# A change to a kernel

A Trainium2 kernel in raw Bass. Each change is traced through the code before it is run; then its result is given, and at the end why.

## The inputs

From the reference program:

~~~python
kernel_name = 'mk_conv_attn_hybrid_d4_conv_nchw96_3a7fa9'
~~~

The reference program's inputs, by name, type and shape:

~~~text
x: float32 [64, 96, 28, 28]
L0_conv_r_w1: float32 [24, 96]
L0_conv_r_b1: float32 [24]
L0_conv_r_w2: float32 [4, 24]
L0_conv_r_b2: float32 [4]
L0_conv_exp_w: float32 [576, 96]
L0_conv_bn1_g: float32 [576]
L0_conv_bn1_b: float32 [576]
L0_conv_bn1_m: float32 [576]
L0_conv_bn1_v: float32 [576]
L0_conv_dw_w: float32 [4, 576, 5, 5]
L0_conv_bn2_g: float32 [576]
L0_conv_bn2_b: float32 [576]
L0_conv_bn2_m: float32 [576]
L0_conv_bn2_v: float32 [576]
L0_conv_se_w1: float32 [24, 576]
L0_conv_se_b1: float32 [24]
L0_conv_se_w2: float32 [576, 24]
L0_conv_se_b2: float32 [576]
L0_conv_pw_w: float32 [4, 96, 576]
L0_conv_bn3_g: float32 [96]
L0_conv_bn3_b: float32 [96]
L0_conv_bn3_m: float32 [96]
L0_conv_bn3_v: float32 [96]
L1_conv_W_in: float32 [96, 384]
L1_conv_b_in: float32 [384]
L1_conv_w_dw: float32 [192, 1, 3, 3]
L1_conv_b_dw: float32 [192]
L1_conv_A_log: float32 [768, 16]
L1_conv_Dp: float32 [768]
L1_conv_W_x: float32 [768, 38]
L1_conv_W_delta: float32 [6, 768]
L1_conv_b_delta: float32 [768]
L1_conv_ln_g: float32 [192]
L1_conv_ln_b: float32 [192]
L1_conv_W_out: float32 [192, 96]
L2_attn_w1: float32 [192, 96]
L2_attn_bn1_gamma: float32 [192]
L2_attn_bn1_beta: float32 [192]
L2_attn_bn1_mean: float32 [192]
L2_attn_bn1_var: float32 [192]
L2_attn_r: float32 [192, 192]
L2_attn_i: float32 [192, 192]
L2_attn_rb: float32 [192]
L2_attn_ib: float32 [192]
L2_attn_w2: float32 [96, 192]
L2_attn_bn2_gamma: float32 [96]
L2_attn_bn2_beta: float32 [96]
L2_attn_bn2_mean: float32 [96]
L2_attn_bn2_var: float32 [96]
L2_ffn_W1: float32 [384, 96]
L2_ffn_b1: float32 [384]
L2_ffn_W2: float32 [96, 384]
L2_ffn_b2: float32 [96]
L3_attn_Wqkv: float32 [96, 288]
L3_attn_bqkv: float32 [288]
L3_attn_Wff: float32 [96, 96]
L3_attn_bff: float32 [96]
L3_ffn_W1: float32 [384, 96]
L3_ffn_b1: float32 [384]
L3_ffn_W2: float32 [96, 384]
L3_ffn_b2: float32 [96]
~~~

## The kernel

This version passes the check below. Parts that the changes do not touch are left out, as marked.

~~~python
import concourse.bass as bass
from concourse import mybir
from contextlib import ExitStack
F32 = mybir.dt.float32
F16 = mybir.dt.float16
F8 = mybir.dt.float8e5
ALU = mybir.AluOpType
ACT = mybir.ActivationFunctionType
C = 96
HW = 28
L = HW * HW
HALF = L // 2
E = 4
HID = 6 * C
T0 = 6
G = 4
GC = C // G
KT = 5
KP = KT * GC
TAPS = T0 * KT * G
M0 = HID // 64
RHID = 24
D2 = 192
NS = 16
S3 = D2 // 64
IMAGES = M0 + S3
DR = 6
NK = 6
DECAYS = 2
PRODS = 2
STATES = 4
BSLOTS = 4
SLOTS = 2
PAIRS = [(s, m, r) for s in range(S3) for m in range(NS // 2) for r in range(2)]
NP = len(PAIRS)
NU = 2 * NP
TURNS = NP // 2
GROUP = NP // S3
HH = 192
FT = 99
FQ = 4
FN = FQ * FT
HFF = 384
PW = 32
PIX = PW * PW
HROWS = 14 * PW
SETUP_LINKS = 51
LEAD_LINKS = 4
TAIL_LINKS = 2
DVE_LINKS = LEAD_LINKS + TAIL_LINKS
TK = 112
NT = L // TK
class Signal:
    def __init__(self, sem, per, first=0):
        self.sem, self.per, self.first = sem, per, first
    def at(self, i, count=None):
        return i * self.per + self.first + (self.per if count is None else count)
def later(i):
    return not (isinstance(i, int) and i == 0)
END = 1000
LOG_EXP = "natural_log_exp_and_others"
MIXER_AT, FFN_AT, ATTN_AT = 12, (58, 84), 70
def slot(k):
    return 2 * k - 0.9
NEAR = 2
SECOND = 1.2
CONVS = (("expand", 0), ("expand", 1), ("expand", 2), ("expand", 3), ("conv", 0, 0), ("conv", 0, 1), ("conv", 1, 0), ("expand", 4), ("conv", 1, 1),
         ("conv", 2, 0), ("expand", 5), ("conv", 2, 1), ("expand", 6), ("conv", 3, 0), ("expand", 7), ("conv", 3, 1), ("expand", 8),
         ("conv", 4, 0), ("conv", 4, 1), ("conv", 5, 0), ("conv", 5, 1))
CONV_SLOTS = (1, 2, 3, 4, 6, 7, 9, 10, 11, 13, 14, 15, 16, 17, 18, 19, 20, 21, 23, 24, 26)
HEAD = {name: slot(k) for name, k in zip(CONVS, CONV_SLOTS)}
HEAD.update({("hidden",): 53.1, ("gate",): 55.1, ("point", 0): 58.1, ("point", 1): 60.3, ("group",): 63.1,
             ("proj", 0): 67.1, ("proj", 1): 69.1, ("proj", 2): 71.1, ("conv3", 0): 73.1, ("conv3", 1): 75.1, ("conv3", 2): 77.1,
             ("dbl",): 81.1, ("delta", 0, 0): 84.3, ("delta", 0, 1): 85.1, ("delta", 1, 0): 87.1, ("delta", 1, 1): 89.1,
             ("mix", 0): 91.1, ("mix", 1): 93.1})
FAR = {("delta", m, h): slot(k) + SECOND * h for m, k in ((2, 8), (3, 12), (4, 22), (5, 25)) for h in range(2)}
AT = {**HEAD, **FAR}
READ_AT = {name: at + (2.4 if name[0] in ("conv", "conv3", "mix") else 1.8) for name, at in HEAD.items()}
READ_AT.update({("hidden",): 54.5, ("gate",): 56.5, ("dbl",): 83.9, ("delta", 0, 0): 86.0, ("delta", 0, 1): 87.0, ("delta", 1, 0): 89.0, ("delta", 1, 1): 91.0})
READ_AT.update({("delta", m, h): AT["delta", m, 0] + (1.4, 1.8)[h] for m in range(NEAR, NK) for h in range(2)})
LOG_AT = {0: (87.6, 88.6, 91.0), 1: (91.6, 92.6, 94.0)}
LOG_AT.update({m: (AT["delta", m, 0] + 3.4, AT["delta", m, 0] + 5.4, AT["delta", m, 0] + 6.9) for m in range(NEAR, NK)})
KERNEL_AT = ((3, 5), (7, 9), (17, 19), (25, 27), (33, 35), (41, 43))
def in_order(places):
    return {name: n for n, name in enumerate(sorted(places, key=places.get))}
FIRST, LOOP, LAST = 0, 1, 2
ORDER = [in_order({("first mix", 0): -2.0, ("first mix", 1): -1.0, **HEAD}), in_order(AT), in_order(FAR)]
def rounds_before(span):
    stage, p = span
    return 0 if stage == FIRST else len(ORDER[FIRST]) + p * len(ORDER[LOOP])
def bank(span, *name):
    return rounds_before(span) + ORDER[span[0]][name] + 1
def go_on(steps, at):
    while steps and min(s.at for s in steps) <= at:
        min(steps, key=lambda s: s.at).next()
class Beside:
    def __init__(self, steps):
        self.steps, self.at = steps, -END
        self.next()
    def next(self):
        self.at = next(self.steps, END + 1)
class Chain:
    def __init__(self, eng, sem, per):
        self.eng, self.sem, self.per, self.at, self.base = eng, sem, per, 0, 0
    def link(self, ins, alone=None):
        self.at += 1
        ins.then_inc(self.sem, 1)
        value = self.base + self.at
        self.eng.wait_ge(self.sem, value)
        if alone is not None:
            alone()
def build(nc, NB, A):
    ctx = ExitStack()
    with ctx:
        def sb(name, shape, dt=F32):
            return ctx.enter_context(nc.sbuf_tensor(name, shape, dt))
        def ps(name, cols):
            return ctx.enter_context(nc.psum_tensor(name, [128, cols], F32))
        def sig(name, per=1, first=0):
            return Signal(ctx.enter_context(nc.semaphore(name)), per, first)
        Y = ps("scan_sum", 512)
        S = ps("state_sum", 1024)
        DP = ps("decay_even", 1024)
        TT = ps("pair", 1024)
        P = ps("bank", 512)
        T = [TT[:, 0:512], TT[:, 512:1024]]
# ... lines 127 to 232 left out
        bc_dram = nc.dram_tensor("bc_rows", [NB, 1 + 2 * NS, L], F32).ap()
        x1_dram = nc.dram_tensor("x1_kept", [NB, C, L], F32).ap()
        hid_dram = nc.dram_tensor("expanded_images", [HID, PIX], F32).ap()
        xx_dram = nc.dram_tensor("conv_in_images", [D2, PIX], F32).ap()
# ... lines 237 to 253 left out
        even_r, odd_r = sig("even_decay", NP), sig("odd_decay", NP)
        drive_r, state_r, folded, prod_r, summed = (sig("drive_ready", NU), sig("state_ready", NU), sig("states_folded", NP),
                                                    sig("prod_ready", NP), sig("summed", NP))
        y_r, xs_r = sig("y_ready", S3), sig("xn_again")
# ... lines 258 to 276 left out
        def param(dst, src):
            loads.append((dst, src))
        def bc(ap, p):
            return ap.partition_broadcast(p)
# ... lines 281 to 305 left out
        PARAMS = 16 * len(loads)
        xg = A["x"].rearrange("b c l -> c b l")
        PG = min(4, NB)
# ... lines 309 to 314 left out
        def decay_of(j):
            return decay[:, j // 2 % DECAYS, :] if j % 2 else DP[:, 0:L]
        def u_of(m):
            return xc[m // 2][:, :] if m % 2 == 0 else xc[m // 2][:, ::-1]
        def rows_in(t, h):
            return rep_in[t % 2][h], 16 * KT * (t // 2 + 1)
        def rows3_in(s):
            return rep3_in[s % 2], 96 * (s // 2 + 1)
        def image_out(c):
            return image_st[c % 2], 32 * (c // 2 + 1)
        def sample_of(t, i):
            return t[i, :, :] if isinstance(i, int) else t[bass.ds(i, 1), :, :].rearrange("b c l -> (b c) l")
        @block.sync
        def _(sp):
            def alone():
                sp.sem_inc(sp_go.sem, 1)
# ... lines 331 to 344 left out
            def load_x(i):
                src = sample_of(A["x"], i)
                if later(i):
                    sp.wait_ge(x1_st.sem, x1_st.at(i, 0))
                sp.dma_start(xin[:, :], src).then_inc(x_in.sem, 16)
            def load_x1(i):
                src = sample_of(x1_dram, i)
                if later(i):
                    sp.wait_ge(x2_r.sem, x2_r.at(i, 0))
                else:
                    sp.wait_ge(x1_st.sem, x1_st.at(0))
                sp.dma_start(x1[:, :], src).then_inc(x1_in.sem, 16)
            def row(i, n, p):
                t = bc_dram[i, 1 + n, :] if isinstance(i, int) else bc_dram[bass.ds(i, 1), 1 + n, :].rearrange("b l -> (b l)")
                return t.partition_broadcast(p)
            def load_b(b, src):
                sp.dma_start(Bb[:, b % BSLOTS, :], src).then_inc(b_ld[b % BSLOTS].sem, 16)
            def pair_rows(i, q):
                return [row(i, NS + 2 * (q % (NS // 2)) + e, 64) for e in range(2)]
            def load_c(q, pair):
                for e, src in enumerate(pair):
                    sp.dma_start(Cb[64 * e:64 * e + 64, q % SLOTS, :], src).then_inc(c_ld[q % SLOTS].sem, 16)
            def inputs(i, ahead):
                yield 0.0
                if ahead:
                    load_x(i + 1)
                yield 20.0
                load_x1(i)
            def b_rows(i, ahead):
                for b in range(BSLOTS, 2 * TURNS + (BSLOTS if ahead else 0)):
                    q, e = divmod(b - BSLOTS, 2)
                    yield 4 * q + 1.9 + 0.8 * e
                    src = row(i if b < 2 * TURNS else i + 1, b % NS, 128)
                    if b == 2 * TURNS:
                        sp.wait_ge(bc_st.sem, bc_st.at(i + 1))
                        alone()
                    sp.wait_ge(drive_r.sem, drive_r.at(i, 4 * q + 2 + e + 1))
                    load_b(b, src)
            def c_rows(i, ahead):
                for q in range(1, TURNS + (1 if ahead else 0)):
                    yield 4 * q - 2.4 if q > 1 else 2.0
                    pair = pair_rows(i if q < TURNS else i + 1, q)
                    if q > 1:
                        sp.wait_ge(prod_r.sem, prod_r.at(i, 2 * q - 2))
                    elif later(i):
                        sp.wait_ge(prod_r.sem, prod_r.at(i, 0))
                    load_c(q, pair)
            def images(i, span):
                for c in range(IMAGES):
                    name = ("expand", c) if c < M0 else ("proj", c - M0)
                    t, row0 = (hid_dram, 64 * c) if c < M0 else (xx_dram, 64 * (c - M0))
                    yield READ_AT[name] + 0.5
                    sp.wait_ge(bank_read.sem, bank(span, *name))
                    for h in range(2):
                        sp.dma_start(t[row0:row0 + 64, 2 * PW + HROWS * h:2 * PW + HROWS * h + HROWS],
                                     image[64 * h:64 * h + 64, c % 2, :]).then_inc(image_st[c % 2].sem, 16)
            def shifted(i, span, h):
                for t in range(T0):
# ... lines 403 to 407 left out
                    for c in range(first, last + 1):
                        stored, count = image_out(c)
                        sp.wait_ge(stored.sem, stored.at(i, count))
                        alone()
                    if t == 0 and not later(i):
                        sp.wait_ge(s_border.sem, 16 * 2 * IMAGES)
                    loaded, _ = rows_in(t, h)
# ... lines 415 to 417 left out
            def shifted3(i, span):
                for s in range(S3):
                    yield max(READ_AT["proj", s] + 2.0, AT["conv3", s - 2] + 1.6 if s >= 2 else 0.0)
                    sp.wait_ge(bank_filled.sem, bank(span, "conv", T0 - 1, s) if s < 2 else bank(span, "conv3", s - 2))
                    alone()
                    stored, count = image_out(M0 + s)
                    sp.wait_ge(stored.sem, stored.at(i, count))
                    loaded, _ = rows3_in(s)
                    for h in range(2):
                        for dy in range(3):
                            src = xx_dram[64 * s:64 * s + 64, PW * (14 * h + 1 + dy):PW * (14 * h + 1 + dy) + HROWS].rearrange("(g c) l -> c g l", g=2)
                            sp.dma_start(rep[32 * dy:32 * dy + 32, s % 2, 2 * h:2 * h + 2, :], src).then_inc(loaded.sem, 16)
            def experts(span):
                yield AT["point", 1] + 3.0
                sp.wait_ge(bank_filled.sem, bank(span, "point", 1))
                sp.dma_start(pww, A["pww"]).then_inc(stack_in.sem, 16)
                yield AT["proj", 2] + 2.0
                sp.wait_ge(bank_filled.sem, bank(span, "proj", 2))
                sp.dma_start(dww, A["dww"]).then_inc(stack_in.sem, 16)
            def lead(i, span):
                return [Beside(images(i, span)), Beside(shifted(i, span, 0)), Beside(shifted(i, span, 1)), Beside(shifted3(i, span)),
                        Beside(experts(span))]
            def period(i, ahead):
                loaders = [Beside(inputs(i, ahead)), Beside(b_rows(i, ahead)), Beside(c_rows(i, ahead))]
                go_on(loaders + (lead(i + 1, (LOOP, i)) if ahead else []), END)
            def store(i):
                sp.wait_ge(o_r.sem, o_r.at(i))
                sp.dma_start(sample_of(A["out"], i), t2[:, :]).then_inc(out_st.sem, 16)
            sp.wait_ge(s_prep.sem, 2)
            load_x(0)
            go_on(lead(0, (FIRST, 0)), END)
            sp.wait_ge(bc_st.sem, bc_st.at(0))
            for b in range(BSLOTS):
# ... lines 451 to 461 left out
        def _(pe):
            def alone():
                pe.sem_inc(pe_go.sem, 1)
            def mm(out, lhsT, rhs, start=True, stop=True):
                return pe.matmul(out, lhsT, rhs, start=start, stop=stop)
# ... lines 467 to 473 left out
            def half(t, h):
                return t[:, h * HALF:(h + 1) * HALF]
            def expand(i, span, c):
                yield AT["expand", c]
                pe.wait_ge(bank_read.sem, bank(span, "expand", c) - 1)
                if c == 0:
                    pe.wait_ge(x_in.sem, x_in.at(i))
                for h in range(2):
                    last = mm(P[64 * h:64 * h + 64, 0:HALF], expT[:, 64 * c:64 * c + 64], half(xin, h))
                last.then_inc(bank_filled.sem, 1)
            def conv(i, span, t, h):
                for dx, wait in enumerate((0.0, 0.3, 0.6, 1.2, 1.5)):
                    yield AT["conv", t, h] + wait
                    if dx == 0:
                        pe.wait_ge(bank_read.sem, bank(span, "conv", t, h) - 1)
                        loaded, count = rows_in(t, h)
                        pe.wait_ge(loaded.sem, loaded.at(i, count))
                        pe.wait_ge(taps_r.sem, taps_r.at(i, 2 * t + 2))
                    for g in range(G):
                        src = rep[0:KP, h, g, :].rearrange("p (y x) -> p y x", x=PW)[:, :, dx:dx + HW]
                        last = mm(P[32 * g:32 * g + 32, 0:HALF], taps[:, t % 2, G * dx + g, :], src, start=dx == 0, stop=dx == KT - 1)
                last.then_inc(bank_filled.sem, 1)
# ... lines 496 to 535 left out
            def pre(i, span):
# ... lines 537 to 565 left out
                last.then_inc(bank_filled.sem, 1)
                yield from steps(i, span, 0, NEAR)
            def steps(i, span, first, end):
                for m in range(first, end):
                    for h in range(2):
                        yield AT["delta", m, h]
                        pe.wait_ge(bank_read.sem, bank(span, "delta", m, h) - 1)
                        mm(P[:, 0:HALF], wdl[64 * h:64 * h + DR, m, :], dbl[64 * h:64 * h + DR, :]).then_inc(bank_filled.sem, 1)
            def scan(i, *between):
                for p in range(NP):
                    pe.wait_ge(state_r.sem, state_r.at(i, 2 * p + 2))
                    if p >= 1 or later(i):
                        pe.wait_ge(prod_r.sem, prod_r.at(i, p))
                    for h in range(2):
                        for e in range(2):
                            j = 2 * p + e
                            last = mm(S[64 * e:64 * e + 64, 512 * h:512 * h + HALF], fold[:, :], half(state[:, j % STATES, :], h))
                    last.then_inc(folded.sem, 1)
                    go_on(between, 2 * p + 2)
                    if p >= 1:
                        summation(i, p - 1)
                    elif later(i):
                        summation(i - 1, NP - 1)
                    go_on(between, 2 * p + 3)
                go_on(between, END)
            def summation(i, p):
                s, m, r = PAIRS[p]
                if p % GROUP == 0:
                    if s >= 1 or later(i):
                        pe.wait_ge(y_r.sem, y_r.at(i, s))
                    pe.wait_ge(xc_in.sem, xc_in.at(i))
# ... lines 597 to 603 left out
            def over_channels(out, t):
                for b in range(S3):
                    last = mm(out[:, 0:HALF], mean192[:, :], t[b], start=b == 0, stop=b == S3 - 1)
                return last
            def gate(i, b):
                for h in range(2):
                    last = mm(T[1][64 * h:64 * h + 64, 0:HALF], winz[:, b, :], xs[:, h * HALF:(h + 1) * HALF])
                last.then_inc(z_mm1.sem, 1)
# ... lines 612 to 642 left out
            def norm(i, at, n, read, counts):
                yield at
                for h in range(2):
                    pe.wait_ge(read.sem, read.at(i, counts[h]))
                    mm(T[h][0:C, 0:HALF], less96[:, :], t2[:, h * HALF:(h + 1) * HALF]).then_inc(lm.sem, 1)
                yield at + 2
                for h in range(2):
                    pe.wait_ge(lq.sem, lq.at(i, 2 * n + h + 1))
                    mm(T[h][0:C, 0:HALF], mean96[:, :], w[1][0:C, h * HALF:(h + 1) * HALF]).then_inc(lv.sem, 1)
# ... lines 652 to 737 left out
                    yield ATTN_AT + 13
                    pe.wait_ge(sm_r.sem, sm_r.at(i, 5))
                    mm(T[h][0:C, 0:HALF], zz[:, :], xa[:, h * HALF:(h + 1) * HALF], stop=False)
                    mm(T[h][0:C, 0:HALF], ident[0:C, 0:C], t2[:, h * HALF:(h + 1) * HALF], start=False).then_inc(a_mm.sem, 1)
            def tail(i):
                yield from post(i)
                yield from mixer(i)
                yield from ffn(i, 0, FFN_AT[0])
                yield from attention(i)
                yield from ffn(i, 1, FFN_AT[1])
            def lead(i, span):
                yield from head(i, span)
                yield from pre(i, span)
            def ahead(i, span):
                return Beside(lead(i, span)), Beside(mix(i + 1, span))
            go_on([Beside(mix(0, (FIRST, 0), True))], END)
            go_on(list(ahead(0, (FIRST, 0))), END)
            scan(0, Beside(steps(0, (LOOP, 0), NEAR, NK)), *ahead(1, (LOOP, 0)))
            with pe.Fori(1, NB - 1) as i:
                scan(i, Beside(tail(i - 1)), Beside(steps(i, (LOOP, i), NEAR, NK)), *ahead(i + 1, (LOOP, i)))
            scan(NB - 1, Beside(tail(NB - 2)), Beside(steps(NB - 1, (LAST, NB - 1), NEAR, NK)))
            summation(NB - 1, NP - 1)
            go_on([Beside(tail(NB - 1))], END)
        def two(t, rows=128):
            return t.rearrange("p (h c) -> p h c", h=2)
        def banks(t, rows=128):
            return t[0:rows, :].rearrange("p (h c) -> p h c", h=2)[:, :, 0:HALF]
        @block.scalar
        def _(act):
            chain = Chain(act, act_s.sem, 1)
            table = [None]
            def exponentials():
                if table[0] != LOG_EXP:
                    act.preload_act_table_set(LOG_EXP)
                table[0] = LOG_EXP
            def ac(out, in_, f, bias=0.0, scale=1.0, **more):
                if f in (ACT.Silu, ACT.Sigmoid, ACT.Sqrt):
                    table[0] = f
                return act.activation(out, in_, f, bias=bias, scale=scale, **more)
            act.wait_ge(s_par.sem, PARAMS)
            act.wait_ge(s_const.sem, 1)
            ac(bn1[:, 3, :], bn1[:, 3, :], ACT.Sqrt, bias=eps[:, 0:1])
            ac(bn2[:, 3, :], bn2[:, 3, :], ACT.Sqrt, bias=eps[:, 0:1])
            ac(bn3[:, 3, :], bn3[:, 3, :], ACT.Sqrt, bias=eps[0:C, 0:1])
            ac(bn5[:, 3, :], bn5[:, 3, :], ACT.Sqrt, bias=eps[0:C, 1:2])
            ac(bnr[:, 3, :], bnr[:, 3, :], ACT.Sqrt, bias=eps[0:C + 1, 1:2])
            ac(alog[:, :, :], alog[:, :, :], ACT.Exp).then_inc(s_prea.sem, 1)
            act.wait_ge(s_prep.sem, 1)
            ac(hdn, P[0:RHID, 0:NB], ACT.Relu, bias=rb1[:, :], scale=1.0 / L).then_inc(s_prea.sem, 1)
            act.wait_ge(s_setup.sem, 2)
            ac(le, lg, ACT.Exp).then_inc(s_prea.sem, 1)
            act.wait_ge(s_setup.sem, 3)
            act.wait_ge(s_cpool.sem, 1)
            def inside(c):
                return image[:, c % 2, :].rearrange("p (y x) -> p y x", x=PW)[:, :, 2:2 + HW]
            def rows_of(t):
                return t[:, 0:HALF].rearrange("p (y x) -> p y x", x=HW)
            def stored(i, c):
                last, count = image_out(c)
                if c >= 2 or later(i):
                    act.wait_ge(last.sem, last.at(i, count - 32))
            def expanded(i, span, c):
                yield READ_AT["expand", c]
                act.wait_ge(bank_filled.sem, bank(span, "expand", c))
                stored(i, c)
                ac(inside(c), rows_of(P), ACT.Silu, bias=bn1[:, 1, c:c + 1], scale=bn1[:, 0, c:c + 1]).then_inc(bank_read.sem, 1)
            def convolved(i, span, t, h):
                yield READ_AT["conv", t, h]
                m = 2 * t + h
                act.wait_ge(bank_filled.sem, bank(span, "conv", t, h))
                ac(dwo[:, m, :], P[:, 0:HALF], ACT.Silu, bias=bn2[:, 1, t:t + 1], scale=bn2[:, 0, t:t + 1],
                   accum_out=ssum[:, m:m + 1]).then_inc(bank_read.sem, 1)
            def shares(i):
                yield AT["mix", 0] - 4
                act.wait_ge(rwc_r.sem, rwc_r.at(i))
                for e in range(E):
                    ac(share[:, e, :], ident[:, :], ACT.Copy, scale=rwc[:, e:e + 1]).then_inc(share_r.sem, 1)
            def mixed(span, first=False):
                names = [("first mix" if first else "mix", n) for n in range(2)]
                yield READ_AT["mix", 0]
                act.wait_ge(bank_filled.sem, bank(span, *names[0]))
                ac(kern[:, :], P[0:KP, 0:TAPS], ACT.Copy)
                ac(pwm[:, 0:288], P[:, TAPS:TAPS + 288], ACT.Copy).then_inc(bank_read.sem, 1)
                yield READ_AT["mix", 1]
                act.wait_ge(bank_filled.sem, bank(span, *names[1]))
                ac(pwm[:, 288:576], P[:, 0:288], ACT.Copy).then_inc(bank_read.sem, 1)
            def head(i, span):
                for name in CONVS:
                    yield from expanded(i, span, name[1]) if name[0] == "expand" else convolved(i, span, *name[1:])
                yield READ_AT["hidden",]
                act.wait_ge(bank_filled.sem, bank(span, "hidden"))
                ac(zse[32:32 + RHID, :], P[32:32 + RHID, 0:1], ACT.Silu, bias=seb1[32:32 + RHID, :], scale=1.0 / L).then_inc(bank_read.sem, 1)
                yield READ_AT["gate",]
                act.wait_ge(bank_filled.sem, bank(span, "gate"))
                ac(sc[:, :], P[:, 0:T0], ACT.Sigmoid).then_inc(bank_read.sem, 1)
                ac(xin[:, :], xin[:, :], ACT.Identity, bias=bn3[:, 1, :]).then_inc(xb_r.sem, 1)
            def pre(i, span):
                yield 66.5
                exponentials()
                act.wait_ge(g_var.sem, g_var.at(i))
                ac(gst[:, 6:7], gst[:, 6:7], ACT.Ln, bias=eps[0:C, 1:2]).then_inc(g_log.sem, 1)
                act.wait_ge(g_log.sem, g_log.at(i))
                ac(gst[:, 6:7], gst[:, 6:7], ACT.Exp, scale=-0.5).then_inc(g_rs.sem, 1)
                act.wait_ge(g_rs.sem, g_rs.at(i))
                ac(gst[:, 7:8], gst[:, 7:8], ACT.Copy, scale=gst[:, 6:7]).then_inc(g_sh.sem, 1)
                act.wait_ge(g_sh.sem, g_sh.at(i))
                ac(xn1, xin[:, :], ACT.Identity, bias=gst[:, 7:8], scale=gst[:, 6:7]).then_inc(xn1_r.sem, 1)
                act.wait_ge(xn1_r.sem, xn1_r.at(i))
                act.dma_start(sample_of(x1_dram, i), xin[:, :]).then_inc(x1_st.sem, 16)
                for s in range(S3):
                    yield READ_AT["proj", s]
                    act.wait_ge(bank_filled.sem, bank(span, "proj", s))
                    stored(i, M0 + s)
                    ac(inside(M0 + s), rows_of(P), ACT.Identity, bias=b_in[:, s:s + 1]).then_inc(bank_read.sem, 1)
                for s in range(S3):
                    yield READ_AT["conv3", s]
                    act.wait_ge(bank_filled.sem, bank(span, "conv3", s))
                    if later(i):
                        act.wait_ge(summed.sem, summed.at(i - 1, GROUP * s + 1))
                    for h in range(2):
                        rows, cols = slice(64 * h, 64 * h + 64), slice(HALF * h, HALF * h + HALF)
                        last = ac(xc[s][rows, cols], P[rows, 0:HALF], ACT.Silu, bias=b3[rows, s:s + 1])
                    last.then_inc(bank_read.sem, 1)
                    act.wait_ge(bank_read.sem, bank(span, "conv3", s))
                    for h in range(2):
                        rows, other, cols = slice(64 * h, 64 * h + 64), slice(64 - 64 * h, 128 - 64 * h), slice(HALF * h, HALF * h + HALF)
                        act.dma_start(xc[s][other, cols], xc[s][rows, cols]).then_inc(xc_in.sem, 16)
                yield READ_AT["dbl",]
                act.wait_ge(bank_filled.sem, bank(span, "dbl"))
                ac(dbl, P[0:64 + DR + 2 * NS, 0:HALF], ACT.Copy).then_inc(bank_read.sem, 1)
                act.wait_ge(bank_read.sem, bank(span, "dbl"))
                for h in range(2):
                    act.dma_start(sample_of(bc_dram[:, 1:, h * HALF:(h + 1) * HALF], i), dbl[64 * h + DR:64 * h + DR + 2 * NS, :]).then_inc(bc_st.sem, 16)
            def positive(i, span, first, end):
                for m in range(first, end):
                    for h in range(2):
                        yield READ_AT["delta", m, h]
                        if h == 0 and m == 0 and later(i):
                            act.wait_ge(drive_r.sem, drive_r.at(i - 1, 2 * GROUP))
                        elif h == 0 and m == NEAR and later(i):
                            act.wait_ge(drive_r.sem, drive_r.at(i, 0))
                        cols = slice(h * HALF, (h + 1) * HALF)
                        act.wait_ge(bank_filled.sem, bank(span, "delta", m, h))
                        ac(delta[:, m, cols], P[:, 0:HALF], ACT.Relu, bias=bdl[:, m:m + 1])
                        ac(du[:, m, cols], P[:, 0:HALF], ACT.Abs, bias=bdl[:, m:m + 1]).then_inc(bank_read.sem, 1)
            def log_exp(i, span, m):
                yield LOG_AT[m][0]
                exponentials()
                act.wait_ge(bank_read.sem, bank(span, "delta", m, 1))
                ac(du[:, m, :], du[:, m, :], ACT.Exp, scale=-1.0).then_inc(dl_e.sem, 1)
            def log_of(i, m):
                yield LOG_AT[m][1]
                exponentials()
                act.wait_ge(dl_e.sem, dl_e.at(i, m + 1))
                ac(du[:, m, :], du[:, m, :], ACT.Ln, bias=eps[:, 3:4]).then_inc(dl_l.sem, 1)
            def logs(i, span):
                yield from log_exp(i, span, 0)
                yield from log_exp(i, span, 1)
                yield from log_of(i, 0)
                yield from log_of(i, 1)
            def far_logs(i, span):
                for m in range(NEAR, NK):
                    yield from log_exp(i, span, m)
                    yield from log_of(i, m)
            def decaying(i, j):
                s, m, r = PAIRS[j // 2]
                k, n = 2 * s + r, 2 * m + j % 2
                exponentials()
                if m == 0:
                    act.wait_ge(dl_r.sem, dl_r.at(i, k + 1))
                back, signal = (2 * DECAYS, odd_r) if j % 2 else (2, even_r)
                if j >= back or later(i):
                    act.wait_ge(state_r.sem, state_r.at(i, j - back + 1))
                ac(decay_of(j), delta[:, k, :], ACT.Exp, scale=alog[:, k, n:n + 1]).then_inc(signal.sem, 1)
            def scan(i, ahead, *between):
                for j in range(2, NU + 2 if ahead else NU, 2):
                    for n in (j + 1, j):
                        if n < NU:
                            decaying(i, n)
                        else:
                            decaying(i + 1, n - NU)
                        go_on(between, j - 2 if n > j else j - 1)
                go_on(between, END)
            def kept(i):
                for s in range(2):
                    yield 2 * GROUP * (s + 1) + 3.5
                    if later(i):
                        act.wait_ge(yc_r.sem, yc_r.at(i - 1))
                    act.wait_ge(summed.sem, summed.at(i, GROUP * (s + 1)))
                    ac(yk[:, s, :], Y[:, 0:HALF], ACT.Copy).then_inc(y_r.sem, 1)
            def post(i):
                yield 0.4
                act.wait_ge(x1_in.sem, x1_in.at(i))
                act.wait_ge(gk_r.sem, gk_r.at(i, 2))
                ac(xs, x1[:, :], ACT.Identity, bias=gk[:, 1:2], scale=gk[:, 0:1]).then_inc(xs_r.sem, 1)
                yield 2.5
                act.wait_ge(summed.sem, summed.at(i))
                ac(y[:, 2, :], Y[:, 0:HALF], ACT.Copy).then_inc(y_r.sem, 1)
                yield from gating(i, 0)
                yield 5.5
                act.wait_ge(yc_r.sem, yc_r.at(i))
                ac(sq, y, ACT.Square).then_inc(sq1_r.sem, 1)
                yield from gating(i, 1)
                yield 6.5
                exponentials()
                act.wait_ge(v1_mm.sem, v1_mm.at(i))
                ac(r192, T[0][:, 0:HALF], ACT.Ln, bias=eps[:, 1:2]).then_inc(ln1_l.sem, 1)
                act.wait_ge(ln1_l.sem, ln1_l.at(i))
                ac(r192, r192, ACT.Exp, scale=-0.5).then_inc(r1_r.sem, 1)
                yield from gating(i, 2)
                yield 11.5
                act.wait_ge(o1_mm.sem, o1_mm.at(i))
                act.wait_ge(out_st.sem, out_st.at(i, 0))
                ac(two(t2[:, :]), banks(TT, C), ACT.Copy).then_inc(x2_r.sem, 1)
            def gating(i, b):
                yield 3.6 + 2 * b
                act.wait_ge(z_mm1.sem, z_mm1.at(i, b + 1))
                ac(sz[:, b, :], T[1][:, 0:HALF], ACT.Silu, bias=b_z[:, b:b + 1]).then_inc(sz_r.sem, 1)
            def norm(i, at, n):
                yield at + 0.5
                cols = [slice(h * HALF, (h + 1) * HALF) for h in range(2)]
                for h in range(2):
                    act.wait_ge(lm.sem, lm.at(i, 2 * n + h + 1))
                    ac(w[0][0:C, cols[h]], T[h][0:C, 0:HALF], ACT.Copy)
                    ac(w[1][0:C, cols[h]], T[h][0:C, 0:HALF], ACT.Square).then_inc(lq.sem, 1)
                yield at + 2.5
                exponentials()
                for h in range(2):
                    act.wait_ge(lv.sem, lv.at(i, 2 * n + h + 1))
                    ac(w[1][0:C, cols[h]], T[h][0:C, 0:HALF], ACT.Ln, bias=eps[0:C, 1:2]).then_inc(ll.sem, 1)
                for h in range(2):
                    act.wait_ge(ll.sem, ll.at(i, 2 * n + h + 1))
                    ac(w[1][0:C, cols[h]], w[1][0:C, cols[h]], ACT.Exp, scale=-0.5).then_inc(lr.sem, 1)
            def mixer(i):
                yield from norm(i, MIXER_AT, 0)
                yield 16.5
                act.wait_ge(ln_r.sem, ln_r.at(i, 1))
                ac(w[2][0:C + 1, 0:1], xa[:, 0:1], ACT.Copy)
                ac(w[2][0:C + 1, 1:FN], xa[:, L - 1:L - FN:-1], ACT.Copy).then_inc(rev_r.sem, 1)
                for p in range(2):
                    yield 18.5 + 2 * p
                    for b in range(2):
                        act.wait_ge(hf_mm.sem, hf_mm.at(i, 2 * p + b + 1))
                        ac(w[3 + b][0:FT, 2 * HH * p:2 * HH * (p + 1)], T[b][0:FT, 0:2 * HH], ACT.Relu).then_inc(hf_r.sem, 1)
                yield 41.5
                act.wait_ge(s_r.sem, s_r.at(i))
                ac(w[4][0:FT, 0:FQ * HH], w[4][0:FT, 0:FQ * HH], ACT.Relu).then_inc(rl_r.sem, 1)
                ac(w[5][0:FT, 0:FQ * HH], w[5][0:FT, 0:FQ * HH], ACT.Relu).then_inc(rl_r.sem, 1)
                yield 43.5
                act.wait_ge(pe_r.sem, pe_r.at(i))
                ac(w[5][0:C, :], t2[:, :], ACT.Identity, bias=bn5[:, 1, :]).then_inc(t2b_r.sem, 1)
                for m in range(2):
# ... lines 990 to 1024 left out
            def tail(i):
                yield from post(i)
                yield from mixer(i)
                yield from ffn(i, 0, FFN_AT[0])
                yield from attention(i)
                yield from ffn(i, 1, FFN_AT[1])
            def lead(i, span):
                yield from head(i, span)
                yield from pre(i, span)
                yield from positive(i, span, 0, NEAR)
            def stacks(i, span):
                yield from shares(i)
                yield from mixed(span)
            def ahead(i, span):
                return Beside(lead(i, span)), Beside(logs(i, span))
            def far(i, span):
                return Beside(kept(i)), Beside(positive(i, span, NEAR, NK)), Beside(far_logs(i, span))
            go_on([Beside(shares(0))], END)
            go_on([Beside(mixed((FIRST, 0), True))], END)
            go_on([*ahead(0, (FIRST, 0)), Beside(stacks(1, (FIRST, 0)))], END)
            decaying(0, 0)
            decaying(0, 1)
            scan(0, True, *far(0, (LOOP, 0)), *ahead(1, (LOOP, 0)), Beside(stacks(2, (LOOP, 0))))
            with act.Fori(1, NB - 1) as i:
                table[0] = None
                scan(i, True, Beside(tail(i - 1)), *far(i, (LOOP, i)), *ahead(i + 1, (LOOP, i)), Beside(stacks(i + 2, (LOOP, i))))
            table[0] = None
            scan(NB - 1, False, Beside(tail(NB - 2)), *far(NB - 1, (LAST, NB - 1)))
            go_on([Beside(tail(NB - 1))], END)
        @block.vector
        def _(v):
            chain = Chain(v, dve_s.sem, DVE_LINKS)
            def alone():
                v.sem_inc(dve_go.sem, 1)
            link = chain.link
            def tt(out, a, b, op):
                return v.tensor_tensor(out, a, b, op)
            def wide(t, q):
                return t[:, :].unsqueeze(1).to_broadcast([FT, q, HH])
# ... lines 1064 to 1095 left out
            def fold_norm(t, rows):
                link(v.reciprocal(t[0:rows, 3, :], t[0:rows, 3, :]))
                link(tt(t[0:rows, 0, :], t[0:rows, 0, :], t[0:rows, 3, :], ALU.mult))
                link(tt(t[0:rows, 2, :], t[0:rows, 2, :], t[0:rows, 0, :], ALU.mult))
                link(tt(t[0:rows, 1, :], t[0:rows, 1, :], t[0:rows, 2, :], ALU.subtract))
# ... lines 1101 to 1120 left out
            def shares(i):
                yield AT["mix", 0] - 6
                v.tensor_copy(rwc[:, :], rw[:, i, :] if isinstance(i, int) else
                              rw[:, bass.ds(i, 1), :].rearrange("p b e -> p (b e)")).then_inc(rwc_r.sem, 1)
# ... lines 1125 to 1141 left out
                v.scalar_tensor_tensor(gst[:, 1:2], gst[:, 4:5], gst[:, 4:5], gst[:, 5:6], ALU.mult, ALU.add).then_inc(g_in.sem, 1)
            def pre(i, span):
                yield 65
                if later(i):
                    v.wait_ge(g_sh.sem, g_sh.at(i, 0))
                v.tensor_copy(gk[:, :], gst[:, 6:8]).then_inc(gk_r.sem, 1)
                v.wait_ge(bank_filled.sem, bank(span, "group"))
                v.tensor_copy(gst[:, 2:4], P[0:C, 0:2]).then_inc(bank_read.sem, 1)
                v.wait_ge(bank_read.sem, bank(span, "group"))
                link(tt(gst[:, 6:7], gst[:, 2:3], gst[:, 2:3], ALU.mult))
                v.tensor_scalar(gst[:, 7:8], gst[:, 2:3], -1.0, None, ALU.mult)
                tt(gst[:, 6:7], gst[:, 3:4], gst[:, 6:7], ALU.subtract).then_inc(g_var.sem, 1)
            def steps(i, first, end):
                for m in range(first, end):
                    yield LOG_AT[m][2]
                    v.wait_ge(dl_l.sem, dl_l.at(i, m + 1))
                    tt(delta[:, m, :], delta[:, m, :], du[:, m, :], ALU.add).then_inc(dl_r.sem, 1)
                    v.wait_ge(xc_in.sem, xc_in.at(i))
                    v.wait_ge(dl_r.sem, dl_r.at(i, m + 1))
                    tt(du[:, m, :], delta[:, m, :], u_of(m), ALU.mult).then_inc(du_r.sem, 1)
            def scan(i, ahead, *between):
                def product(i, p):
                    q = p // 2
                    v.wait_ge(c_ld[q % SLOTS].sem, c_ld[q % SLOTS].at(i, 32 * (q // SLOTS + 1)))
                    v.wait_ge(folded.sem, folded.at(i, p + 1))
                    if p >= PRODS or later(i):
                        v.wait_ge(summed.sem, summed.at(i, p - PRODS + 1))
                    tt(two(prod[:, p % PRODS, :]), banks(S), two(Cb[:, q % SLOTS, :]), ALU.mult).then_inc(prod_r.sem, 1)
                def driving(i, j):
                    s, m, r = PAIRS[j // 2]
                    b = 2 * (j // 4) + j % 2
                    v.wait_ge(b_ld[b % BSLOTS].sem, b_ld[b % BSLOTS].at(i, 16 * (b // BSLOTS + 1)))
                    if m == 0:
                        v.wait_ge(du_r.sem, du_r.at(i, 2 * s + r + 1))
                    if j >= 2 or later(i):
                        v.wait_ge(state_r.sem, state_r.at(i, j - 1))
                    tt(drive[:, j % 2, :], du[:, 2 * s + r, :], Bb[:, b % BSLOTS, :], ALU.mult).then_inc(drive_r.sem, 1)
                def scanning(j):
                    if j % 2 == 0:
                        v.wait_ge(even_r.sem, even_r.at(i, j // 2 + 1))
                    else:
                        v.wait_ge(odd_r.sem, odd_r.at(i, j // 2 + 1))
                    v.wait_ge(drive_r.sem, drive_r.at(i, j + 1))
                    v.tensor_tensor_scan(state[:, j % STATES, :], decay_of(j), drive[:, j % 2, :], 0.0,
                                         ALU.mult, ALU.add).then_inc(state_r.sem, 1)
                if i is None:
                    product(NB - 1, NP - 1)
                    return
                if not later(i):
                    driving(i, 0)
                for p in range(NP):
                    scanning(2 * p)
                    go_on(between, 2 * p)
                    scanning(2 * p + 1)
                    if p < NP - 1:
                        driving(i, 2 * p + 2)
                    elif ahead:
                        driving(i + 1, 0)
                    if p >= 1:
                        product(i, p - 1)
                    elif later(i):
                        product(i - 1, NP - 1)
                    go_on(between, 2 * p + 1)
                go_on(between, END)
            def post(i):
                yield 4
                v.wait_ge(m1_mm.sem, m1_mm.at(i))
                tt(y[:, 2, :], y[:, 2, :], T[0][:, 0:HALF], ALU.subtract)
                tt(y[:, 0:2, :], yk[:, :, :], T[0][:, 0:HALF].unsqueeze(1).to_broadcast([128, 2, HALF]), ALU.subtract).then_inc(yc_r.sem, 1)
                yield 8
                v.wait_ge(r1_r.sem, r1_r.at(i))
                v.wait_ge(yc_r.sem, yc_r.at(i))
                for b in range(S3):
                    v.scalar_tensor_tensor(y[:, b, :], y[:, b, :], ln_g[:, b:b + 1], r192, ALU.mult, ALU.mult).then_inc(yg_r.sem, 1)
                yield 9
                for b in range(S3):
                    v.wait_ge(sz_r.sem, sz_r.at(i, b + 1))
                    v.wait_ge(yg_r.sem, yg_r.at(i, b + 1))
                    v.scalar_tensor_tensor(y[:, b, :], y[:, b, :], ln_b[:, b:b + 1], sz[:, b, :], ALU.add, ALU.mult).then_inc(yn_r.sem, 1)
            def norm(i, at, n, out, **more):
                yield at + 3
                v.wait_ge(lr.sem, lr.at(i, 2 * n + 2))
                alone()
                v.tensor_tensor(out, w[0][0:C, :], w[1][0:C, :], ALU.mult, **more).then_inc(ln_r.sem, 1)
            def mixer(i):
                yield MIXER_AT
                v.wait_ge(x2_r.sem, x2_r.at(i))
                yield from norm(i, MIXER_AT, 0, xa[0:C, :])
                yield 22
                v.wait_ge(hf_r.sem, hf_r.at(i))
                tt(he, f4(3), f4(4), ALU.add).then_inc(fold_r.sem, 1)
                tt(ho, f4(3), f4(4), ALU.subtract).then_inc(fold_r.sem, 1)
                for p in range(2):
                    cols = slice(2 * p, 2 * p + 2)
# ... lines 1236 to 1304 left out
            def f4(n):
                return w[n][0:FT, 0:FQ * HH].rearrange("p (q c) -> p q c", q=FQ)
            def fl(n):
                return w[n][0:FT, 0:FQ * HH]
            def tail(i):
                yield from post(i)
                yield from mixer(i)
                yield FFN_AT[0]
                v.wait_ge(t3_r.sem, t3_r.at(i))
                yield from ffn(i, 0, FFN_AT[0])
                yield from attention(i)
                yield FFN_AT[1]
                v.wait_ge(a_r.sem, a_r.at(i))
                yield from ffn(i, 1, FFN_AT[1])
            def lead(i, span):
                yield from head(i, span)
                yield from pre(i, span)
                yield from steps(i, 0, NEAR)
            assert chain.at == SETUP_LINKS, chain.at
            go_on([Beside(shares(0))], END)
            go_on([Beside(lead(0, (FIRST, 0))), Beside(shares(1))], END)
            scan(0, True, Beside(steps(0, NEAR, NK)), Beside(lead(1, (LOOP, 0))), Beside(shares(2)))
            done = SETUP_LINKS + 2 * LEAD_LINKS
            assert chain.at == done, chain.at
            with v.Fori(1, NB - 1) as i:
                chain.base, chain.at = done - DVE_LINKS + i * DVE_LINKS, 0
                scan(i, True, Beside(tail(i - 1)), Beside(steps(i, NEAR, NK)), Beside(lead(i + 1, (LOOP, i))), Beside(shares(i + 2)))
                assert chain.at == DVE_LINKS, chain.at
            chain.base, chain.at = done + (NB - 2) * DVE_LINKS, 0
            scan(NB - 1, False, Beside(tail(NB - 2)), Beside(steps(NB - 1, NEAR, NK)))
            scan(None, False)
            v.wait_ge(xs_r.sem, xs_r.at(NB - 2))
            v.tensor_copy(gk[:, :], gst[:, 6:8]).then_inc(gk_r.sem, 1)
            go_on([Beside(tail(NB - 1))], END)
        @block.gpsimd
        def _(pool):
            def alone():
                pool.sem_inc(pool_go.sem, 1)
            pool.memset(image[:, :, :], 0.0).then_inc(s_cpool.sem, 1)
            pool.wait_ge(s_par.sem, PARAMS)
            def lead(i, span):
                for t in range(T0):
                    for part in range(2):
                        yield KERNEL_AT[t][part]
                        if part == 0:
                            if t >= 2:
                                pool.wait_ge(bank_filled.sem, bank(span, "conv", t - 2, 1))
                            elif t == 0:
                                pool.wait_ge(bank_read.sem, rounds_before(span) if span[0] != FIRST else 2)
                            alone()
                        n = KT * G // 2
                        cols = slice(n * part, n * part + n)
                        values = kern[:, t * KT * G + n * part:t * KT * G + n * part + n]
                        pool.tensor_tensor(taps[:, t % 2, cols, :], values.unsqueeze(2).to_broadcast([KP, n, 32]),
                                           cmask[:, :].unsqueeze(1).to_broadcast([KP, n, 32]), ALU.mult).then_inc(taps_r.sem, 1)
            def driving(i, j):
                s, m, r = PAIRS[j // 2]
                b = 2 * (j // 4) + j % 2
                pool.wait_ge(b_ld[b % BSLOTS].sem, b_ld[b % BSLOTS].at(i, 16 * (b // BSLOTS + 1)))
                if m == 0:
                    pool.wait_ge(du_r.sem, du_r.at(i, 2 * s + r + 1))
                pool.wait_ge(drive_r.sem, drive_r.at(i, j))
                pool.tensor_tensor(drive[:, j % 2, :], du[:, 2 * s + r, :], Bb[:, b % BSLOTS, :], ALU.mult).then_inc(drive_r.sem, 1)
            def scan(i, *between):
                for j in range(1, NU, 2):
                    driving(i, j)
                    go_on(between, j)
                go_on(between, END)
            go_on([Beside(lead(0, (FIRST, 0)))], END)
            scan(0, Beside(lead(1, (LOOP, 0))))
            with pool.Fori(1, NB - 1) as i:
                scan(i, Beside(lead(i + 1, (LOOP, i))))
            scan(NB - 1)
def lay_out(p, NB):
    import numpy as np
    f = {k: np.asarray(v) for k, v in p.items()}
    a = {}
    a["x"] = f["x"].reshape(NB, C, L)
    chunk = np.array([[64 * m + p % 64 for m in range(M0)] for p in range(128)])
    held = (np.arange(128) % 32 < GC)[:, None] & np.ones((1, T0), bool)
    tile = np.where(held, np.array([[C * t + GC * (p // 32) + p % 32 for t in range(T0)] for p in range(128)]), 0)
    bn = lambda n: np.stack([f[n + "_" + s] for s in ("g", "b", "m", "v")])
    a["expT"] = f["L0_conv_exp_w"].T
    dw = f["L0_conv_dw_w"].reshape(E, T0, G, GC, KT, KT)
    a["dww"] = dw.transpose(4, 3, 0, 1, 5, 2).reshape(KP, E, TAPS)
    a["cmask"] = np.arange(KP)[:, None] % GC == np.arange(32)[None]
    a["pww"] = np.where(held, f["L0_conv_pw_w"][:, :, tile], 0).transpose(2, 0, 3, 1).reshape(128, E, T0 * C)
    a["seT1"] = np.where(held, f["L0_conv_se_w1"][:, tile], 0).transpose(1, 2, 0)
    a["seT2"] = np.where(held[:, :, None], f["L0_conv_se_w2"][tile], 0).transpose(2, 1, 0)
    a["seb1"], a["seb2"] = f["L0_conv_se_b1"][:, None], np.where(held, f["L0_conv_se_b2"][tile], 0)
    a["bn1"] = bn("L0_conv_bn1")[:, chunk].transpose(1, 0, 2)
    a["bn2"] = np.where(held, bn("L0_conv_bn2")[:, tile], np.array([1, 0, 0, 1])[:, None, None]).transpose(1, 0, 2)
    a["bn3"] = bn("L0_conv_bn3").T[:, :, None]
    a["rT1"], a["rT2"] = f["L0_conv_r_w1"].T, f["L0_conv_r_w2"].T
    a["rb1"], a["rb2"] = f["L0_conv_r_b1"][:, None], f["L0_conv_r_b2"]
    a["bn3"] = bn("L0_conv_bn3").T[:, :, None]
    third = np.array([[64 * s + p % 64 for s in range(S3)] for p in range(128)])
    a["win"], a["b_in"] = f["L1_conv_W_in"][:, :D2].reshape(C, S3, 64), f["L1_conv_b_in"][third]
# ... lines 1403 to 1440 left out
def kernel(**inputs):
    import numpy as np
    import concourse.bacc as bacc
    from concourse.bass_utils import run_bass_kernel_spmd
    n_samples = np.asarray(inputs["x"]).shape[0]
    nc = bacc.Bacc("TRN2", target_bir_lowering=False, num_devices=1)
    arrays = {f"in_{name}": a for name, a in lay_out(inputs, n_samples).items()}
    args = {name[3:]: nc.dram_tensor(name, a.shape, F32, kind="ExternalInput").ap() for name, a in arrays.items()}
    args["out"] = nc.dram_tensor("out_dram", (n_samples, C, L), F32, kind="ExternalOutput").ap()
    build(nc, n_samples, args)
    r = run_bass_kernel_spmd(nc, [arrays], core_ids=[0])
    return np.asarray(r.results[0]["out_dram"]).reshape(n_samples, C, HW, HW)
~~~

## The check

Each version is built for the chip and then run in the instruction-level simulator with its race detector on. The run must end, and the outputs must be finite and agree with the reference within bounds. A version can fail by a data race, a semaphore race, a deadlock, NaN or inf, wrong values, a read of memory that it has not written, or a refusal by the build. The simulator fills memory that was never written with NaN and refuses most reads of bytes that still belong to an earlier tile.

## Change 1, to the kernel above

~~~diff
--- before.py
+++ after.py
@@ -59,6 +59,7 @@
     return not (isinstance(i, int) and i == 0)
 END = 1000
 LOG_EXP = "natural_log_exp_and_others"
+SILU = "silu_and_others"
 MIXER_AT, FFN_AT, ATTN_AT = 12, (58, 84), 70
 def slot(k):
     return 2 * k - 0.9
@@ -770,8 +771,12 @@
                 if table[0] != LOG_EXP:
                     act.preload_act_table_set(LOG_EXP)
                 table[0] = LOG_EXP
+            def gates():
+                if table[0] != SILU:
+                    act.preload_act_table_set(SILU)
+                table[0] = SILU
             def ac(out, in_, f, bias=0.0, scale=1.0, **more):
-                if f in (ACT.Silu, ACT.Sigmoid, ACT.Sqrt):
+                if f in (ACT.Sigmoid, ACT.Sqrt):
                     table[0] = f
                 return act.activation(out, in_, f, bias=bias, scale=scale, **more)
             act.wait_ge(s_par.sem, PARAMS)
@@ -798,12 +803,14 @@
                     act.wait_ge(last.sem, last.at(i, count - 32))
             def expanded(i, span, c):
                 yield READ_AT["expand", c]
+                gates()
                 act.wait_ge(bank_filled.sem, bank(span, "expand", c))
                 stored(i, c)
                 ac(inside(c), rows_of(P), ACT.Silu, bias=bn1[:, 1, c:c + 1], scale=bn1[:, 0, c:c + 1]).then_inc(bank_read.sem, 1)
             def convolved(i, span, t, h):
                 yield READ_AT["conv", t, h]
                 m = 2 * t + h
+                gates()
                 act.wait_ge(bank_filled.sem, bank(span, "conv", t, h))
                 ac(dwo[:, m, :], P[:, 0:HALF], ACT.Silu, bias=bn2[:, 1, t:t + 1], scale=bn2[:, 0, t:t + 1],
                    accum_out=ssum[:, m:m + 1]).then_inc(bank_read.sem, 1)
@@ -825,6 +832,7 @@
                 for name in CONVS:
                     yield from expanded(i, span, name[1]) if name[0] == "expand" else convolved(i, span, *name[1:])
                 yield READ_AT["hidden",]
+                gates()
                 act.wait_ge(bank_filled.sem, bank(span, "hidden"))
                 ac(zse[32:32 + RHID, :], P[32:32 + RHID, 0:1], ACT.Silu, bias=seb1[32:32 + RHID, :], scale=1.0 / L).then_inc(bank_read.sem, 1)
                 yield READ_AT["gate",]
@@ -851,6 +859,7 @@
                     ac(inside(M0 + s), rows_of(P), ACT.Identity, bias=b_in[:, s:s + 1]).then_inc(bank_read.sem, 1)
                 for s in range(S3):
                     yield READ_AT["conv3", s]
+                    gates()
                     act.wait_ge(bank_filled.sem, bank(span, "conv3", s))
                     if later(i):
                         act.wait_ge(summed.sem, summed.at(i - 1, GROUP * s + 1))
@@ -911,12 +920,12 @@
                 ac(decay_of(j), delta[:, k, :], ACT.Exp, scale=alog[:, k, n:n + 1]).then_inc(signal.sem, 1)
             def scan(i, ahead, *between):
                 for j in range(2, NU + 2 if ahead else NU, 2):
-                    for n in (j + 1, j):
+                    for n in (j, j + 1):
                         if n < NU:
                             decaying(i, n)
                         else:
                             decaying(i + 1, n - NU)
-                        go_on(between, j - 2 if n > j else j - 1)
+                        go_on(between, j - 1.5 if n == j else j - 1)
                 go_on(between, END)
             def kept(i):
                 for s in range(2):
@@ -951,6 +960,7 @@
                 ac(two(t2[:, :]), banks(TT, C), ACT.Copy).then_inc(x2_r.sem, 1)
             def gating(i, b):
                 yield 3.6 + 2 * b
+                gates()
                 act.wait_ge(z_mm1.sem, z_mm1.at(i, b + 1))
                 ac(sz[:, b, :], T[1][:, 0:HALF], ACT.Silu, bias=b_z[:, b:b + 1]).then_inc(sz_r.sem, 1)
             def norm(i, at, n):
@@ -1174,6 +1184,7 @@
                     if m == 0:
                         v.wait_ge(du_r.sem, du_r.at(i, 2 * s + r + 1))
                     if j >= 2 or later(i):
+                        v.wait_ge(drive_r.sem, drive_r.at(i, j))
                         v.wait_ge(state_r.sem, state_r.at(i, j - 1))
                     tt(drive[:, j % 2, :], du[:, 2 * s + r, :], Bb[:, b % BSLOTS, :], ALU.mult).then_inc(drive_r.sem, 1)
                 def scanning(j):
@@ -1192,11 +1203,11 @@
                 for p in range(NP):
                     scanning(2 * p)
                     go_on(between, 2 * p)
-                    scanning(2 * p + 1)
                     if p < NP - 1:
                         driving(i, 2 * p + 2)
                     elif ahead:
                         driving(i + 1, 0)
+                    scanning(2 * p + 1)
                     if p >= 1:
                         product(i, p - 1)
                     elif later(i):
@@ -1364,6 +1375,8 @@
                 if m == 0:
                     pool.wait_ge(du_r.sem, du_r.at(i, 2 * s + r + 1))
                 pool.wait_ge(drive_r.sem, drive_r.at(i, j))
+                if j >= 2 or later(i):
+                    pool.wait_ge(state_r.sem, state_r.at(i, j - 1))
                 pool.tensor_tensor(drive[:, j % 2, :], du[:, 2 * s + r, :], Bb[:, b % BSLOTS, :], ALU.mult).then_inc(drive_r.sem, 1)
             def scan(i, *between):
                 for j in range(1, NU, 2):
~~~

### Trace

1. Hunks in diff order.
 - `SILU = "silu_and_others"`: a new table-set name.
 - `gates()`: preloads that set. `ac` no longer writes `table[0]` for Silu.
 - `gates()` is called in `expanded`, `convolved`, hidden, conv3 and `gating`. These are ACT instructions only.
 - ACT `scan`: the order (j+1, j) becomes (j, j+1), and the first `go_on` limit becomes j-1.5. Touches `DP`, `decay`, `even_r`, `odd_r`, `state_r`.
 - DVE `driving`: adds a wait on `drive_r`.
 - DVE `scan`: `driving(2p+2)` moves ahead of `scanning(2p+1)`. Touches `drive`, `Bb`, `du`.
 - Pool `driving`: adds a wait on `state_r`.

2. Sizes: S3=3 and NS/2=8, so NP=48, NU=96, GROUP=16, TURNS=24. `drive_r` and `state_r` advance 96 per image.

3. Does the early DVE drive overwrite live data? `driving(2p+2)` writes `drive[:, 0]`, whose last reader is scan 2p. It waits `state_r.at(i, j - 1)` with j=2p+2, value 2p+1, so scans 0..2p are complete. First trip, j=2: `state_r` 1. Middle trip, j=50: 49. Last trip, `driving(i+1,0)`: at(i+1,-1)=96(i+1)-1, so scan 94 is complete. That wait closes it.

4. Does the Pool drive lose its protection? Drive j=2p+1 writes `drive[:, 1]`, read by scan 2p-1. Formerly drive 2p stood behind scan 2p-1 on the DVE queue; now it precedes it. The added `pool.wait_ge(state_r.sem, state_r.at(i, j - 1))` demands 2p, so scans 0..2p-1. For j=1 of a later image it demands 96i, every scan of the previous image. For i=0, j=1 nothing has been read yet. The lost order is restored by that line.

5. Can the two incrementers of `drive_r` exchange places? Drive 2p+2 on DVE waits `drive_r.at(i, j)`=2p+2, so Pool drive 2p+1 is in. Drive 2p+3 on Pool waits 2p+3. `driving(i+1,0)` waits 96(i+1), so Pool's drive 95 is in. Each value is reached by one increment only. The SP loads of `Bb` (waits 4q+3 and 4q+4), `positive` (32, or 96i) and the scans therefore keep their meaning.

6. Cycle between DVE and Pool? DVE stands at drive 2p+2 waiting for Pool drive 2p+1. Pool needs drive 2p (issued one trip earlier), scan 2p-1 (also earlier) and its `Bb` row. p=0: scan 0, Pool drive 1 at `drive_r` 1, then DVE drive 2, then scan 1. No wait points back at scan 2p+1.

7. Are the other inputs of the earlier drive available? Row b for j=4q+8 is loaded after drive 4q+2 or 4q+3, far back. Wrap: `driving(i+1,0)` needs b=48, loaded at 89.9 on SP after `bc_st.at(i+1)` and `drive_r` 91; the dbl read stands at 83.9. `du_r.at(i+1,1)` comes from the DVE step at 91.0, run before trip p=47. In the last image `ahead` is False, so there is no drive. Available in each case.

8. ACT decay order. Even n writes `DP` after `state_r` n-1, i.e. scan n-2, its last reader. Odd n waits n-3, i.e. scan n-4, the last user of the same `decay` slot. Decays 0 and 1 are issued before `scan`; j=2 gives 2 (waits 1) and 3 (another slot). At j=96, decays (i+1,0) and (i+1,1) use at(i+1,-1) and at(i+1,-2). `even_r` and `odd_r` are separate semaphores, so swapping them mixes no counts. No PSUM bank conflict in `DP` arises, because each write still waits for the completed scan.

9. Does `decaying(j)` now block ACT work that scan j-2 needs? Before it ACT has run all items up to j-3. With j=2p+2, DVE before scan 2p has run items up to 2p-1=j-3. It also did product p-2, which needs fold p-2 and summations only through p-4. PE reaches fold p-2 after its items up to 2p-3. ACT items in (j-3, j-1.5] follow decay j; nothing before scan j-2 needs them.

10. Items now placed before the odd decay: at j=4, `yield 2.5` of `post` equals j-1.5, so it precedes decay 5. It waits `summed.at(i)` of the previous image, whose last summation PE runs at p=0 after scans 0 and 1 and product 47 of that image. None needs decay 5. `post` at 0.4 precedes decay 3 and needs data of the previous scan.

11. `kept` at 35.5: at j=38 it now follows decay 38, which waits scan 36. Scan 36 needs product 16, hence fold 16 and 15 summations, not `y_r`. Summation 16 waits for `kept`; product 18, after scan 39, needs fold 18, and decay 39 follows `kept`. `kept` needs summation 15, run by PE at p=16. At 67.5 the same figures shift by 32 for decays and scans, and by 16 for products, folds, summations and p. No cycle.

12. Does the new limit reorder items among themselves? `go_on` always takes the smallest `at`, so limits alter only their position against decays. The shared bank `P` handshake keeps its round order. State slots: product p-2 still precedes scans 2p and 2p+1, so fold p-2 is done before `state` is reused.

13. Cross-engine items: DVE mixer at 12 waits `x2_r` from ACT's 11.5. ACT runs it after decay 14, which needs scan 12; DVE runs scan 12 before that item. DVE items in (2p-1,2p] always follow scan 2p, so this pattern holds generally. Hidden parts of post, mixer, ffn and attention cannot be read.

14. Tables: is a wrong set active? `gates()` precedes each printed Silu, and `exponentials()` follows on change. Sigmoid sets `table[0] = f`, so the next `gates()` preloads again. `Fori` starts with `table[0] = None`. A Silu in the hidden lines might leave `table[0]` stale, but the Trainium skill's ScalarE page says a back-end pass puts a load before every activation that needs one, so staleness costs only time. Identity, Copy, Relu, Abs and Square run under either set: the page names relu, copy, identity and abs as being in every set, and the pass covers Square. The page does not list `silu_and_others`; the Trainium skill does not say whether the name is accepted. It follows the named pattern, and a residual build risk remains.

15. Weighing: every removed queue order has a replacing wait and no cycle closes. The riskiest access is Pool's write of `drive[:, 1]`, closed by the new `state_r.at(i, j - 1)` wait. The forecast is a pass, with the unlisted set name and the hidden items as what remains.

Verdict before the run: it passes the check (chance of passing: 85 in 100).

### Result

The version deadlocked.

~~~text
DeadlockException: Deadlock detected!
simulate(): machine quiescent with 11 timeline(s) still parked — deadlock:
  Core 0: DVE waits for ACT, ACT waits for DVE.
  The program has branches, so an instruction said to be still to come may never run.
  Core 0: DVE is stuck at I-8600 (TensorTensor, kernel.py:1071): delta_log (Sem139) is 6 and must be >= 7. ACT I-6057 (Activation, kernel.py:781) would add 1, but comes 2 instructions after I-6053, where ACT is stuck; 11 more instructions would add to it.
  Core 0: ACT is stuck at I-6053 (Activation, kernel.py:781): state_ready (Sem151) is 92 and must be >= 93. DVE I-8606 (TensorScalarPtr, kernel.py:1196) would add 1, but comes 4 instructions after I-8600, where DVE is stuck; 195 more instructions would add to it.
  Core 0: SP is stuck at I-733 (DMACopy, kernel.py:367): prod_ready (Sem153) is 45 and must be >= 46. DVE I-8617 (TensorTensor, kernel.py:1071) would add 1, but comes 10 instructions after I-8600, where DVE is stuck; 98 more instructions w
~~~

## Trying a fix

DVE waits for `delta_log` 7, which is `dl_l.at(1, 1)` in `steps`, placed at 91.0 and run after scan 91. ACT waits for `state_ready` 93, which is decay 94 waiting for scan 92. The SP line, where the message is cut, only follows. `logs` yields 87.6, 91.6, 88.6, 92.6, so `log_of(i, 0)` cannot run before 91.6. Formerly decay 95 needed only scan 91, and `go_on(between, 92)` issued that log before decay 94. The swapped order stops at 91 after decay 93, then issues decay 94. The changed ACT `scan` set this off. A repair must run items through `j` before decay `j + 2`. Raising the limit after the odd decay does so for every generator; reordering `logs` would cure this pair alone.

~~~diff
--- before.py
+++ after.py
@@ -926,5 +926,5 @@
                         else:
                             decaying(i + 1, n - NU)
-                        go_on(between, j - 1.5 if n == j else j - 1)
+                        go_on(between, j - 1.5 if n == j else j)
                 go_on(between, END)
             def kept(i):
~~~

After decay 93 the limit is 92, so the items at 91.6 and 88.6 precede decay 94, and DVE can reach scan 92. Each even decay again follows the same ACT items as in the passing kernel. Odd decays now follow more items, but those already preceded the even decay before them, so they need no later scan. No count or space changes. Left-out tail items and a second hidden cycle in the looped part remain the risk; a pass is likely. Chance of passing: 85 in 100.

The patched version passed the check.

The run confirms that the deadlock is gone and that no second one was hidden in the simulated program; it was not run on a chip. The patch moves only the items in (j-1, j], from after decay `j + 2` to before it; what each odd decay follows stays as change 1 had it, and is more than in the passing kernel. "A repair must" is too strong: yielding `log_of(i, 0)` ahead of `log_exp(i, 1)` in `logs` would break this cycle too. "Those already preceded the even decay" fails for the items in (j-2, j-1.5], with `j` the even decay: they run between decay `j` and decay `j + 1`.

## Why change 1 failed

A blocked wait holds everything later in that engine's program, and a generator's item cannot run before the largest `yield` that precedes it. The first is how an engine runs its instruction stream; the second is in `go_on` and `Beside`. Before the change the odd decay, which looks four states back, went first, and the limit after it let the late items through before the even decay, which looks only two back. A chip would hang too, as each engine runs its own instruction stream and synchronises by semaphores.

The trace in hindsight. Step 9 failed: "ACT items in (j-3, j-1.5] follow decay j; nothing before scan j-2 needs them." With j=94 that window is (91, 92.5], and `logs` has an item in it that holds back one nominally at 88.6. The claim was made without listing the window's items or reading `logs`. The same step's "Before it ACT has run all items up to j-3" is false for that item too: at j=94 it is placed at 88.6, below 91, and has not run.

Step 12 saw that `go_on` takes the smallest `at`, yet did not ask what happens when a late item hides an earlier one. Step 13's "this pattern holds generally" is false: it covers only DVE items in (2p-1,2p], such as 12, while 91.0 lies in (90,91] and runs between two scans. Step 15's "no cycle closes" rests on these claims and is false with them.

Step 7 named the 91.0 item and said that it runs before trip p=47, but did not follow its `dl_l` wait back to ACT. `LOG_AT`, `logs` and the two limits, all printed, were enough to find the cycle by hand. The patched version moves one of those limits and passes.

To carry over. When a change moves scheduled side work relative to a blocking instruction, list every item in the shifted window at its effective time, the largest `yield` so far in its generator, and compare the peer engine's wait with the count it has reached.
